# A change to a kernel

A Trainium2 kernel in raw Bass. Each change is traced through the code before it is run; then its result is given, and at the end why.

## The inputs

From the reference program:

~~~python
kernel_name = 'mk_macaron_d1_jaxref_r8_82bf64'
_drawn_inputs = setup_inputs
def setup_inputs(seed: int=0):
    np.random.seed(seed)
    _w = jnp.asarray
    def _L0_attn_setup():
        import jax, jax.numpy as jnp
        import numpy as np
        GAMMA = 0.96875
        H = 128
        B = 4
        L = 256
        key = jax.random.key(seed)
        k0, k1, k2, k3, k4 = jax.random.split(key, 5)
        x = jax.random.normal(k0, (B, L, H), dtype=jnp.float32)
        weight_q = jax.random.normal(k1, (H, H), dtype=jnp.float32) / H
        weight_k = jax.random.normal(k2, (H, H), dtype=jnp.float32) / H
        weight_v = jax.random.normal(k3, (H, H), dtype=jnp.float32) / H
        theta = jax.random.normal(k4, (H,), dtype=jnp.float32) / H
        return {'x': x, 'weight_q': weight_q, 'weight_k': weight_k, 'weight_v': weight_v, 'theta': theta}
    _L0_attn_in = _L0_attn_setup()
    def _L0_ffn_setup():
        import jax, jax.numpy as jnp
        import numpy as np
        B, S, D, H, E, F, K = (2, 128, 128, 16, 8, 512, 2)
        EPS = 1e-05
        def _layernorm(x, g, b):
            mu = jnp.mean(x, axis=-1, keepdims=True)
            var = jnp.mean(jnp.square(x - mu), axis=-1, keepdims=True)
            return (x - mu) * jax.lax.rsqrt(var + EPS) * g + b
        key = jax.random.key(seed)
        ks = jax.random.split(key, 12)
        w = lambda k, shape: jax.random.normal(k, shape, dtype=jnp.float32) * 0.02
        return {'x': jax.random.normal(ks[0], (B, S, D), dtype=jnp.float32), 'ln1_g': jnp.ones((D,), jnp.float32), 'ln1_b': jnp.zeros((D,), jnp.float32), 'ln2_g': jnp.ones((D,), jnp.float32), 'ln2_b': jnp.zeros((D,), jnp.float32), 'Wq': w(ks[1], (D, D)), 'Wk': w(ks[2], (D, D)), 'Wv': w(ks[3], (D, D)), 'Wo': w(ks[4], (D, D)), 'Wg': w(ks[5], (D, E)), 'W1': w(ks[6], (E, D, F)), 'b1': jnp.zeros((E, F), jnp.float32), 'W2': w(ks[7], (E, F, D)), 'b2': jnp.zeros((E, D), jnp.float32)}
    _L0_ffn_in = _L0_ffn_setup()
    _d = {'L0_attn_x': _L0_attn_in['x'], 'L0_attn_weight_q': _L0_attn_in['weight_q'], 'L0_attn_weight_k': _L0_attn_in['weight_k'], 'L0_attn_weight_v': _L0_attn_in['weight_v'], 'L0_attn_theta': _L0_attn_in['theta'], 'L0_ffn_ln1_g': _L0_ffn_in['ln1_g'], 'L0_ffn_ln1_b': _L0_ffn_in['ln1_b'], 'L0_ffn_ln2_g': _L0_ffn_in['ln2_g'], 'L0_ffn_ln2_b': _L0_ffn_in['ln2_b'], 'L0_ffn_Wq': _L0_ffn_in['Wq'], 'L0_ffn_Wk': _L0_ffn_in['Wk'], 'L0_ffn_Wv': _L0_ffn_in['Wv'], 'L0_ffn_Wo': _L0_ffn_in['Wo'], 'L0_ffn_Wg': _L0_ffn_in['Wg'], 'L0_ffn_W1': _L0_ffn_in['W1'], 'L0_ffn_b1': _L0_ffn_in['b1'], 'L0_ffn_W2': _L0_ffn_in['W2'], 'L0_ffn_b2': _L0_ffn_in['b2']}
    _x0 = _d['L0_attn_x']
    _d['L0_attn_x'] = jax.random.normal(jax.random.fold_in(jax.random.key(seed), 1), (4, 1024, 128), dtype=_x0.dtype)
    del _x0
    return _d
def setup_inputs(seed=0):
    import zlib
    import numpy as np
    out = dict(_drawn_inputs(seed))
    spreads = {'L0_ffn_ln1_g': (1.0, 0.6),
     'L0_ffn_ln1_b': (0.0, 0.8),
     'L0_ffn_ln2_g': (1.0, 0.6),
     'L0_ffn_ln2_b': (0.0, 0.737),
     'L0_ffn_b1': (0.0, 0.799),
     'L0_ffn_b2': (0.0, 0.444)}
    factors = {'L0_ffn_Wq': 8.0, 'L0_ffn_Wk': 8.0, 'L0_ffn_Wv': 8.0, 'L0_ffn_Wo': 8.0, 'L0_ffn_W1': 3.011}
    for name, (base, spread) in spreads.items():
        noise = np.random.default_rng([zlib.crc32(name.encode()), seed]).standard_normal(out[name].shape)
        drawn = base * np.exp(spread * noise) if base else spread * noise
        out[name] = jnp.asarray(drawn.astype(out[name].dtype))
    for name, factor in factors.items():
        out[name] = (out[name] * factor).astype(out[name].dtype)
    return out
~~~

## The kernel

This version passes the check below. Parts that the changes do not touch are left out, as marked.

~~~python
from contextlib import ExitStack
import concourse.bass as bass
from concourse import mybir
ALU = mybir.AluOpType
ACT = mybir.ActivationFunctionType
F32 = mybir.dt.float32
I32 = mybir.dt.int32
BF16 = mybir.dt.bfloat16
AX = mybir.AxisListType
P = 128
D = 128
BATCH, SEQ = 4, 1024
TOK = BATCH * SEQ
TILES = TOK // P
CHUNKS = TILES // 4
HEADS, DH = 16, 8
GH = 4
GROUPS = BATCH * HEADS // GH
PAIRS = GH // 2
KT = SEQ // P
ROWS = 64
EXPERTS, FF = 8, 512
FB = FF // P
BLOCKS = EXPERTS * FB
# ... lines 25 to 30 stand in the diff
AT_PLACE, AT_WEIGHT = D, D + 1
CLEARS = 52
# ... lines 33 to 39 stand in the diff
Q_PARTS = (0, 0, 1, 1, 0, 2)
K_PARTS = (0, 1, 0, 1, 2, 0)
MAX_ROW = 8 * len(Q_PARTS)
SCORE_ROWS = MAX_ROW + 3
C_IDENT, C_MASK, C_ROW, C_COL, C_RANK = 0, 128, 256, 384, 385
# ... lines 45 to 51 stand in the diff
C_SPARE = C_DEST + 2 * KT
C_END = C_SPARE + 2 * MOE_TILES
# ... lines 54 to 61 left out
def asides(g):
    jobs = {}
# ... lines 64 to 67 left out
        jobs[3] = ("nm", g, 1)
    if g + 1 < GROUPS:
        jobs[12] = ("nm", g + 1, 0)
    b, gi = mixed_batch(g), g % 4
    if b is not None and gi < 2:
        c = 2 * b + gi
# ... lines 74 to 84 stand in the diff
        order += [(layer, "turn", 0), (layer, "turn", 1)]
        order += [(layer, what, c) for c in range(2) for what in ("k", "q", "v")]
        for g in range(-1, GROUPS):
            jobs = asides(g)
            for s in range(16):
                if g >= 0:
                    order += [(layer, "s", g, s, 0), (layer, "s", g, s, 1)]
                if s in jobs:
# ... lines 93 to 99 stand in the diff
    for layer in range(2):
# ... lines 101 to 108 left out
        order.append((layer, "ctx", GROUPS - 1, 1))
# ... lines 110 to 116 stand in the diff
def m_bank(i):
    return 2 + 2 * (i % 2)
class Chain:
    def __init__(self, eng, sem, apart=None):
        self.eng, self.sem, self.n, self.base, self.apart = eng, sem, 0, 0, apart
    def link(self, ins):
        self.mark(ins)
        self.need()
    def mark(self, ins):
        self.n += 1
        ins.then_inc(self.sem, 1)
    def need(self):
        self.eng.wait_ge(self.sem, self.base + self.n)
        if self.apart and not isinstance(self.base, int):
            self.apart()
# ... lines 132 to 138 left out
def macaron(nc, x_in, small_in, w, out):
    with ExitStack() as ctx:
        def sb(name, shape, dt=F32):
            return ctx.enter_context(nc.sbuf_tensor(name, shape, dt))
        def sem(name):
            return ctx.enter_context(nc.semaphore(name))
        x = sb("x", [P, TILES * D])
        qkv = sb("qkv", [P, 3 * TILES * D])
        cx = qkv[:, 0:TILES * D]
# ... lines 148 to 150 left out
        wqkv_sb, wo_sb, wg_sb, rw_sb, tab = (part[n] for n in ("wqkv", "wo", "wg", "rw", "table"))
        cols = part["cols"]
        ident_b = sb("ident_b", [P, P], BF16)
        st = sb("st", [P, TILES * 6])
        mean = sb("mean", [P, TILES])
        var = sb("var", [P, TILES])
        rstd = sb("rstd", [P, TILES])
        rstd2 = sb("rstd2", [P, TILES])
        shift = sb("shift", [P, TILES])
# ... lines 160 to 166 stand in the diff
        mv2 = sb("mv2", [P, 4, 2])
        rs2 = sb("rs2", [P, 4])
        var2 = sb("var2", [P, 4])
        inverse_root = sb("inverse_root", [P, 4])
        gate = sb("gate", [P, 10, KT, EXPERTS])
        gs = sb("gs", [P, 10, KT])
        pos = sb("pos", [P, KT, EXPERTS])
        before = sb("before", [P, KT, EXPERTS])
        carry = sb("carry", [P, EXPERTS])
        counts = sb("counts", [P, EXPERTS])
        place = sb("place", [P, KT, 2])
        idx = sb("idx", [P, TILES, 2], I32)
        listed = sb("listed", [1, 2, MOE_TILES], I32)
        ones = sb("ones", [P, P])
        wt = [sb(f"wt{i}", [P, W_ROW]) for i in range(NWT)]
        xt = [sb(f"xt{i}", [P, 2, WIDE]) for i in range(NWT)]
# ... lines 183 to 200 left out
        with ExitStack() as phase:
            def at_(name, shape, dt=F32):
                return phase.enter_context(nc.sbuf_tensor(name, shape, dt))
# ... lines 204 to 207 left out
        with ExitStack() as phase:
            def at_(name, shape, dt=F32):
                return phase.enter_context(nc.sbuf_tensor(name, shape, dt))[:, :]
# ... lines 211 to 218 left out
        raw = [qkv[:, 9216 + 512 * i:9728 + 512 * i] for i in range(2)]
# ... lines 220 to 226 stand in the diff
        nm_dram = nc.dram_tensor("nm_scratch", [2, 48, P], BF16, kind="Internal").ap()
        ps = ctx.enter_context(nc.psum_tensor("ps", [P, 8, 512], F32))
        ident = tab[:, C_IDENT:C_IDENT + P]
        x_loaded = [sem(f"x_loaded{i}") for i in range(X_LOADS)]
# ... lines 231 to 237 left out
        s_filled, s_taken = sem("s_filled"), sem("s_taken")
        max_filled, max_taken = sem("max_filled"), sem("max_taken")
# ... lines 240 to 242 left out
        stack_loaded = [sem(f"stack_loaded{i}") for i in range(3)]
        neg_ready, nm_ready, nm_written = sem("neg_ready"), sem("nm_ready"), sem("nm_written")
        nm_stacked = [sem(f"nm_stacked{i}") for i in range(2)]
        x2_ready, x_halved, ln_ready, zn2_ready = (sem("x2_ready"), sem("x_halved"), sem("ln_ready"),
# ... lines 247 to 252 stand in the diff
        xt_loaded = [sem(f"xt_loaded{i}") for i in range(NWT)]
        mx_turned, mx_ready, h_filled, gelu_done, y_filled, my_ready, y_ready = (
            sem("mx_turned"), sem("mx_ready"), sem("h_filled"), sem("gelu_done"), sem("y_filled"),
            sem("my_ready"), sem("y_ready"))
# ... lines 257 to 274 left out
        def _(sp):
# ... lines 276 to 327 left out
            def clear_rows(pieces):
                if pieces[0] == 0:
                    sp.wait_ge(stacks_clear, 1)
                for i in pieces:
                    sp.dma_start(rows_dram.rearrange("(p a) d -> p (a d)", p=P)[:, i * CLEAR:(i + 1) * CLEAR],
# ... lines 333 to 351 stand in the diff
                    for k in range(2):
# ... lines 353 to 373 left out
        def _(pool):
# ... lines 375 to 416 left out
            def split_chunk(layer, c):
                for a, name in ((0, "k"), (1, "q")):
                    pool.wait_ge(s_taken, S_SLOT[layer, name, c] + 1)
                    pool.wait_ge(part_written, 32 * (layer * CHUNKS + c // 2 * 2))
                    parts(pool, chain, left, a, c % 2).then_inc(split_done[a], 1)
            def residual(layer, c):
                n = layer * CHUNKS + c
                for j in range(4):
                    t = 4 * c + j
                    last = pool.tensor_scalar(x2[:, j * D:(j + 1) * D], x[:, t * D:(t + 1) * D], mean[:, t:t + 1],
                                              rstd[:, t:t + 1], ALU.subtract, ALU.mult)
                chain.link(last)
                pool.wait_ge(s_taken, S_SLOT[layer, "wo", c] + 1)
                pool.tensor_tensor(x2, x2, wo_out, ALU.add).then_inc(x2_ready, 1)
                pool.wait_ge(x2_ready, n + 1)
                chain.link(pool.tensor_scalar(wo_out, x2, 0.5, None, ALU.mult))
                xs = x[:, c * 512:(c + 1) * 512]
                pool.tensor_tensor(xs, xs, wo_out, ALU.add).then_inc(x_halved, 1)
            def norm2(layer, c):
                n, b = layer * CHUNKS + c, c // 2
                pool.wait_ge(ln_ready, n + 1)
                chain.link(pool.tensor_scalar(var2[:, :], mv2[:, :, 1], EPS, None, ALU.add))
                chain.link(pool.tensor_tensor(rs2[:, :], var2[:, :], inverse_root[:, :], ALU.pow))
                if layer * BATCH + b >= 2:
                    pool.wait_ge(scattered[b % 2], 16 * 2 * KT * ((layer * BATCH + b) // 2))
                for j in range(4):
                    last = pool.tensor_scalar(zn2[:, b % 2, 0, c % 2 * 4 + j, 0:D], x2[:, j * D:(j + 1) * D],
                                              mv2[:, j, 0:1], rs2[:, j:j + 1], ALU.subtract, ALU.mult)
                last.then_inc(zn2_ready, 1)
                pool.wait_ge(zn2_ready, n + 1)
                some = slice(c % 2 * 4, c % 2 * 4 + 4)
                pool.tensor_copy(zn2[:, b % 2, 1, some, 0:D], zn2[:, b % 2, 0, some, 0:D])
                pool.tensor_scalar(zn2[:, b % 2, :, some, AT_PLACE],
                                   tab[:, C_DEST:C_DEST + 2 * KT].rearrange("p (k t) -> p k t", k=2)[:, :, some],
                                   float(2 * layer * TOK + b), None, ALU.add).then_inc(row_ready, 1)
            def add_before(layer, b):
# ... lines 453 to 458 stand in the diff
                                                  ALU.add))
                pool.tensor_tensor(carry[:, :], before[:, KT - 1, :], gate[:, 8, KT - 1, :],
                                   ALU.add).then_inc(before_ready, 1)
            def scatter(layer, b, tiles):
                pool.wait_ge(placed, layer * BATCH + b + 1)
                pool.wait_ge(row_ready, 2 * (layer * BATCH + b + 1))
                if layer == 0:
                    pool.wait_ge(rows_clear, 16 * CLEARS)
                for t in tiles:
                    for k in range(2):
# ... lines 469 to 476 stand in the diff
                        pool.indirect_dma_start(
                            y_dram, bass.IndirectOffsetOnAxis(ap=goes[n % NY][:, h:h + 1], axis=0),
                            ysb[n % NY][:, h, :], None).then_inc(y_sent[n % NY], 16)
            def attend(layer):
# ... lines 481 to 483 left out
                for g in range(-1, GROUPS):
# ... lines 485 to 501 left out
                    if b is not None and gi == 3:
# ... lines 503 to 513 stand in the diff
                    pool.tensor_tensor(rqd[u].rearrange("p (b t) -> p b t", b=BATCH),
                                       rq[u].rearrange("p (b t) -> p b t", b=BATCH),
                                       tab[:, C_ROW:C_ROW + P].unsqueeze(1).broadcast_to([P, BATCH, P]),
                                       ALU.mult).then_inc(rqd_ready, 1)
# ... lines 518 to 532 left out
        def _(act):
# ... lines 534 to 602 left out
            def attend(layer):
                for g in range(-1, GROUPS):
                    G, jobs = layer * GROUPS + g, asides(g)
                    for s in range(16):
# ... lines 607 to 612 left out
                        for u in range(GH):
# ... lines 614 to 621 left out
                                act.wait_ge(pv_done, step - 2)
# ... lines 623 to 637 stand in the diff
                        act.wait_ge(y_filled, n - 1)
# ... lines 639 to 647 stand in the diff
                std(3)
# ... lines 649 to 689 left out
        def _(dve):
# ... lines 691 to 729 left out
            def context(layer, g, half):
                i = M_SLOT[layer, "ctx", g, half]
                dve.wait_ge(max_filled, i + 1)
                src = ps[:, m_bank(i), :].rearrange("p (t h n) -> p t h n", t=4, h=GH)
                rd = rden[:, half, :].rearrange("p (t h) -> p t h", t=4)
                chain.link(dve.reciprocal(rd, src[:, :, :, DH]))
                tile = (g // 4) * KT + 4 * half
                dst = cx[:, tile * D:(tile + 4) * D].rearrange("p (t n) -> p t n", t=4)
                dve.tensor_tensor(dst[:, :, g % 4 * 32:g % 4 * 32 + 32].rearrange("p t (h n) -> p t h n", h=GH),
                                  src[:, :, :, 0:DH], rd.unsqueeze(3).broadcast_to([P, 4, GH, DH]),
                                  ALU.mult).then_inc(max_taken, 1)
# ... lines 741 to 755 left out
            def attend(layer):
                for g in range(-1, GROUPS):
                    for s in range(16):
# ... lines 759 to 766 left out
                        if s == 4 and g >= 1:
                            context(layer, g - 1, 1)
# ... lines 769 to 781 stand in the diff
                    return
# ... lines 783 to 793 left out
                if gi == 3 and s < 5:
# ... lines 795 to 800 stand in the diff
                return gs[:, i, :].unsqueeze(2).broadcast_to([P, KT, EXPERTS])
            def ln2_stats(layer, c):
                dve.wait_ge(x2_ready, layer * CHUNKS + c + 1)
                for j in range(4):
                    last = dve.bn_stats(st2[:, j, :], x2[:, j * D:(j + 1) * D])
                chain.mark(last)
            def ln2_mean(layer, c):
                chain.need()
                if layer or c:
                    dve.wait_ge(zn2_ready, layer * CHUNKS + c)
                for j in range(4):
                    last = dve.bn_aggr(mv2[:, j, :], st2[:, j, :])
                last.then_inc(ln_ready, 1)
# ... lines 814 to 820 stand in the diff
                    dve.tensor_tensor(gate[:, 1], gate[:, 0], wide(0), ALU.subtract).then_inc(lm_ready, 1)
# ... lines 822 to 874 left out
                elif k in (19, 20):
                    chain.need()
# ... lines 877 to 883 stand in the diff
                    link = dve.tensor_tensor(gate[:, 7], gate[:, 4 if k == 22 else 6], gate[:, 9], ALU.mult)
# ... lines 885 to 887 left out
                else:
                    chain.need()
                    dve.tensor_copy(idx[:, b * KT:(b + 1) * KT, :], place[:, :, :]).then_inc(placed, 1)
# ... lines 891 to 927 stand in the diff
                    n = first + i
# ... lines 929 to 941 stand in the diff
                        dve.wait_ge(y_sent[n % NY], 32 * (n // NY))
# ... lines 943 to 947 left out
                    for h in range(2):
# ... lines 949 to 960 stand in the diff
                        dve.wait_ge(y_loaded[c // 2], 32 * (layer + 1))
                    xs = x[:, :].rearrange("p (b c d) -> p b c d", b=BATCH, c=KT)[:, :, c, :]
# ... lines 963 to 1035 left out
        def _(pe):
            mm = pe.matmul
            def turn4(bank, src):
                for j in range(4):
                    last = pe.transpose(ps[:, bank, j * P:(j + 1) * P], src[:, j * P:(j + 1) * P], ident)
                return last
# ... lines 1042 to 1051 left out
            def aside(layer, job):
# ... lines 1053 to 1097 left out
                elif what == "pre":
                    pe.wait_ge(before_ready, layer * BATCH + job[1] + 1)
                    bank = s_slot(layer, *job)
                    to = ps[:, bank, 0:KT * EXPERTS]
                    mm(to, tab[:, C_EARLIER:C_EARLIER + P], gate[:, 8].rearrange("p t e -> p (t e)"), start=True,
                       stop=False)
# ... lines 1104 to 1109 stand in the diff
                    g, half = job[1:]
# ... lines 1111 to 1120 left out
            def score(layer, g, s, u):
                G = layer * GROUPS + g
# ... lines 1123 to 1165 left out
            def attend(layer):
# ... lines 1167 to 1186 left out
                            turn_context(layer, g, 0)
# ... lines 1188 to 1214 stand in the diff
                def down(i):
                    n = first + i
                    pe.wait_ge(gelu_done, FB * (n + 1))
                    if n >= 2:
# ... lines 1219 to 1238 stand in the diff
                    pe.wait_ge(rz_ready, c + 1)
# ... lines 1240 to 1293 left out
def constants():
# ... lines 1295 to 1302 left out
    t[:, C_RANK:C_RANK + EXPERTS] = EXPERTS - np.arange(EXPERTS)
# ... lines 1304 to 1309 stand in the diff
    t[:, C_SPARE:C_SPARE + 2 * MOE_TILES] = (1 + 4 * TOK + SLOTS * np.arange(MOE_TILES)[None, :, None]
# ... lines 1311 to 1342 left out
~~~

## The check

Each version is built for the chip and then run in the instruction-level simulator with its race detector on. The run must end, and the outputs must be finite and agree with the reference within bounds. A version can fail by a data race, a semaphore race, a deadlock, NaN or inf, wrong values, a read of memory that it has not written, or a refusal by the build. The simulator fills memory that was never written with NaN and refuses most reads of bytes that still belong to an earlier tile.

## Change 1, to the kernel above

~~~diff
--- before.py
+++ after.py
@@ -25,6 +25,8 @@
 X_LOADS = 4
 SLOTS = 256
 MOE_TILES = (2 * TOK + EXPERTS * (SLOTS - 1)) // SLOTS
+EARLY = -(-(2 * (TOK - SEQ) - EXPERTS * (SLOTS - 1)) // SLOTS)
+REST = MOE_TILES - EARLY
 REGION = TOK
 ROOM = EXPERTS * REGION + MOE_TILES * SLOTS
 WIDE = D + 2
@@ -33,7 +35,7 @@
 CLEAR = ROOM * WIDE // P // CLEARS
 W_B1, W_B2, W_ROW = 2 * FF, 2 * FF + FB, 2 * FF + FB + D
 NWT = 5
-NY = 4
+NY = 8
 EPS = 1e-5
 SCALE = float(DH) ** -0.5
 GAMMA = 0.96875
@@ -45,7 +47,8 @@
 C_EARLIER = C_RANK + EXPERTS
 C_BASE = C_EARLIER + P
 C_STEPS = C_BASE + EXPERTS
-C_UPTO = C_STEPS + REGION // SLOTS
+C_FULL = C_STEPS + REGION // SLOTS
+C_UPTO = C_FULL + REGION // SLOTS
 C_TILE = C_UPTO + EXPERTS * EXPERTS
 C_FIRST = C_TILE + MOE_TILES
 C_DEST = C_FIRST + MOE_TILES
@@ -74,11 +77,18 @@
         jobs.update({0: ("cx", c), 2: ("wo", c), 13: ("zt", c), 15: ("lg", c)})
     if b is not None and gi == 2:
         jobs[13] = ("pre", b)
+    if g == GROUPS - 1:
+        jobs[1] = ("cnt",)
+        jobs[14] = ("cx", CHUNKS - 2)
     return jobs
 def mixed_batch(g):
     return g // 4 - 1 if g >= 4 else None
-TAIL = (("cx", CHUNKS - 2), ("cx", CHUNKS - 1), ("wo", CHUNKS - 2), ("wo", CHUNKS - 1), ("zt", CHUNKS - 2),
-        ("zt", CHUNKS - 1), ("lg", CHUNKS - 2), ("lg", CHUNKS - 1), ("pre", BATCH - 1), ("cnt",))
+LAST = CHUNKS - 1
+LATE = (("wo", LAST - 1), ("cx", LAST), ("wo", LAST), ("zt", LAST - 1), ("lg", LAST - 1), ("zt", LAST),
+        ("lg", LAST), ("pre", BATCH - 1), ("cnt",))
+LATE_AT = {0: LATE[2:3], 1: LATE[3:4], 2: LATE[4:5], 3: LATE[5:6], 4: LATE[6:7], 7: LATE[7:9]}
+def late(layer, job):
+    return layer * len(LATE) + LATE.index(job)
 def score_slots():
     order = []
     for layer in range(2):
@@ -93,7 +103,6 @@
                     order.append((layer,) + jobs[s])
                 if g >= 0:
                     order += [(layer, "s", g, s, 2), (layer, "s", g, s, 3)]
-        order += [(layer,) + job for job in TAIL]
     return {key: i for i, key in enumerate(order)}
 def max_slots():
     order = []
@@ -110,7 +119,7 @@
     return {key: i for i, key in enumerate(order)}
 S_SLOT = score_slots()
 M_SLOT = max_slots()
-S_LAST = [S_SLOT[layer, "cnt"] + 1 for layer in range(2)]
+S_LAST = [S_SLOT[layer, "s", GROUPS - 1, 15, 3] + 1 for layer in range(2)]
 M_LAST = [M_SLOT[layer, "ctx", GROUPS - 1, 1] + 1 for layer in range(2)]
 def s_bank(i):
     return RING[i % len(RING)]
@@ -160,7 +169,7 @@
         sd = sb("sd", [P, TILES])
         ta = sb("ta", [P, TILES])
         tb = sb("tb", [P, TILES])
-        wo_out, x2 = (sb(n, [P, 512])[:, :] for n in ("wo_out", "x2"))
+        wo_out, x2, x2b = (sb(n, [P, 512])[:, :] for n in ("wo_out", "x2", "x2b"))
         cxt, mtf = ([sb(f"{n}{i}", [P, 512])[:, :] for i in range(2)] for n in ("cxt", "mtf"))
         zn2 = sb("zn2", [P, 2, 2, KT, WIDE])
         st2 = sb("st2", [P, 4, 6])
@@ -220,7 +229,7 @@
         left = qkv[:, 10240:10752]
         az = [qkv[:, 10752 + 512 * i:11264 + 512 * i] for i in range(2)]
         y_sb = qkv[:, 0:2 * TILES * D].rearrange("p (k c n) -> p k c n", k=2, c=KT)
-        plan = qkv[0:1, 6144:6144 + 8 * MOE_TILES * EXPERTS].rearrange("o (a n) -> o a n", a=8)
+        plan = qkv[0:1, 6144:6144 + 9 * MOE_TILES * EXPERTS].rearrange("o (a n) -> o a n", a=9)
         rows_dram = nc.dram_tensor("rows_scratch", [ROOM, WIDE], F32, kind="Internal").ap()
         y_dram = nc.dram_tensor("y_scratch", [1 + 2 * 2 * TOK + MOE_TILES * SLOTS, D], F32, kind="Internal").ap()
         part_dram = nc.dram_tensor("part_scratch", [2, BATCH, 2, 3, P, SEQ], BF16, kind="Internal").ap()
@@ -247,6 +256,8 @@
                                                    sem("zn2_ready"))
         lm_ready, ex_ready, chosen, before_ready, placed = (sem("lm_ready"), sem("ex_ready"), sem("chosen"),
                                                             sem("before_ready"), sem("placed"))
+        late_filled, root_ready, copied = sem("late_filled"), sem("root_ready"), sem("copied")
+        late_taken = [sem(f"late_taken{i}") for i in range(2)]
         scattered = [sem(f"scattered{i}") for i in range(2)]
         list_ready, rows_clear, row_ready = sem("list_ready"), sem("rows_clear"), sem("row_ready")
         wt_loaded = [sem(f"wt_loaded{i}") for i in range(NWT)]
@@ -333,19 +344,23 @@
                                  wt[0][:, 0:CLEAR]).then_inc(rows_clear, 16)
             def mix(layer):
                 first = layer * MOE_TILES
-                sp.wait_ge(list_ready, layer + 1)
+                sp.wait_ge(list_ready, 2 * layer + 1)
                 def row_of(i):
                     return sp.value_load(listed[0:1, 1, i:i + 1], min_val=0, max_val=ROOM - SLOTS)
                 def load(i):
                     n = first + i
                     if n >= NWT:
                         sp.wait_ge(y_ready, n - NWT + 1)
+                    if i == EARLY:
+                        sp.wait_ge(list_ready, 2 * layer + 2)
                     e = sp.value_load(listed[0:1, 0, i:i + 1], min_val=0, max_val=EXPERTS - 1)
                     sp.dma_start(wt[n % NWT][:, :], w[bass.ds(e, 1), :, :].rearrange("o p n -> (o p) n")
                                  ).then_inc(wt_loaded[n % NWT], 16)
                     if i == 0:
-                        for half in range(2):
-                            sp.wait_ge(scattered[half], 16 * 2 * KT * (layer * BATCH // 2 + BATCH // 2))
+                        sp.wait_ge(scattered[0], 16 * 2 * KT * (2 * layer + 2))
+                        sp.wait_ge(scattered[1], 16 * 2 * KT * (2 * layer + 1))
+                    if i == EARLY:
+                        sp.wait_ge(scattered[1], 16 * 2 * KT * (2 * layer + 2))
                     sp.dma_start(xt[n % NWT][:, :, :], rows_dram[bass.ds(row_of(i), SLOTS), :].rearrange(
                         "(p h) d -> p h d", h=2)).then_inc(xt_loaded[n % NWT], 16)
                 def load_sums(o):
@@ -453,6 +468,8 @@
                 pool.wait_ge(chosen, layer * BATCH + b + 1)
                 if b:
                     pool.wait_ge(s_filled, S_SLOT[layer, "pre", b - 1] + 1)
+                if b == BATCH - 1:
+                    pool.wait_ge(s_filled, S_SLOT[layer, "cnt"] + 1)
                 chain.link(pool.tensor_copy(before[:, 0, :], carry[:, :]))
                 for t in range(1, KT):
                     chain.link(pool.tensor_tensor(before[:, t, :], before[:, t - 1, :], gate[:, 8, t - 1, :],
@@ -469,8 +486,25 @@
                         pool.indirect_dma_start(
                             rows_dram, bass.IndirectOffsetOnAxis(ap=idx[:, b * KT + t, k:k + 1], axis=0),
                             zn2[:, b % 2, k, t, :], None).then_inc(scattered[b % 2], 16)
+            def root(layer, c):
+                n = layer * CHUNKS + c
+                pool.wait_ge(ln_ready, n + 1)
+                pool.wait_ge(zn2_ready, n)
+                chain.link(pool.tensor_scalar(var2[:, :], mv2[:, :, 1], EPS, None, ALU.add))
+                pool.tensor_tensor(rs2[:, :], var2[:, :], inverse_root[:, :], ALU.pow).then_inc(root_ready, 1)
             def send(layer):
+                b = BATCH - 1
+                root(layer, LAST - 1)
+                root(layer, LAST)
+                pool.tensor_scalar(zn2[:, b % 2, :, :, AT_PLACE],
+                                   tab[:, C_DEST:C_DEST + 2 * KT].rearrange("p (k t) -> p k t", k=2),
+                                   float(2 * layer * TOK + b), None, ALU.add).then_inc(row_ready, 2)
                 for i in range(MOE_TILES):
+                    if i == 5:
+                        add_before(layer, b)
+                    if i == 6:
+                        pool.wait_ge(copied, 2 * (layer + 1))
+                        scatter(layer, b, range(KT))
                     n = layer * MOE_TILES + i
                     pool.wait_ge(y_ready, n + 1)
                     for h in range(2):
@@ -503,11 +537,6 @@
                         scatter(layer, b, range(KT // 2, KT))
                     if chunk_of(g + 1) is not None:
                         normed(layer, chunk_of(g + 1))
-                for c in (CHUNKS - 2, CHUNKS - 1):
-                    residual(layer, c)
-                    norm2(layer, c)
-                add_before(layer, BATCH - 1)
-                scatter(layer, BATCH - 1, range(KT))
             def retain():
                 def one(c, u):
                     pool.wait_ge(rq_ready, c + 1)
@@ -623,15 +652,38 @@
                             act.activation(pbuf[:, step % 3, u, :], ps[:, s_bank(i), :], ACT.Exp,
                                            scale=SCALE).then_inc(s_taken, 1)
                 keep_context(layer, GROUPS - 1, 1)
-                for job in TAIL:
-                    if job[0] == "pre":
-                        expo(layer, BATCH - 1)
-                    aside(layer, job)
+            def late_aside(layer, job):
+                i = late(layer, job)
+                act.wait_ge(late_filled, i + 1)
+                bank = ps[:, i % 2, :]
+                what = job[0]
+                if what == "cx":
+                    ins = act.activation(cxt[job[1] % 2], bank, ACT.Copy)
+                elif what == "zt":
+                    ins = act.activation(mtf[job[1] % 2], bank, ACT.Identity, scale=cols[:, 2:3], bias=cols[:, 3:4])
+                elif what == "lg":
+                    half = job[1] % 2
+                    act.wait_ge(lm_ready, layer * BATCH + BATCH - 1)
+                    ins = act.activation(gate[:, 0, 4 * half:4 * half + 4, :],
+                                         bank[:, 0:4 * EXPERTS].rearrange("p (t e) -> p t e", t=4), ACT.Copy)
+                elif what == "pre":
+                    ins = act.activation(pos[:, :, :], bank[:, 0:KT * EXPERTS].rearrange("p (t e) -> p t e", t=KT),
+                                         ACT.Copy)
+                else:
+                    ins = act.activation(counts[:, :], bank[:, 0:EXPERTS], ACT.Copy)
+                ins.then_inc(late_taken[i % 2], 1)
+            def copy_rows(layer, c):
+                b, some = BATCH - 1, slice(c % 2 * 4, c % 2 * 4 + 4)
+                act.wait_ge(zn2_ready, layer * CHUNKS + c + 1)
+                act.activation(zn2[:, b % 2, 1, some, 0:D], zn2[:, b % 2, 0, some, 0:D], ACT.Copy).then_inc(copied, 1)
             def expo(layer, b):
                 act.wait_ge(lm_ready, layer * BATCH + b + 1)
                 act.activation(gate[:, 2, :, :], gate[:, 1, :, :], ACT.Exp).then_inc(ex_ready, 1)
             def mix(layer):
+                late_aside(layer, ("cx", LAST))
                 for i in range(MOE_TILES):
+                    if i == 6:
+                        expo(layer, BATCH - 1)
                     n = layer * MOE_TILES + i
                     act.wait_ge(wt_loaded[n % NWT], 16 * (n // NWT + 1))
                     if n >= 2:
@@ -639,9 +691,14 @@
                     for f in range(FB):
                         if f % 2 == 0:
                             act.wait_ge(h_filled, 2 * n + f // 2 + 1)
-                        act.activation(mh[n % 2][:, f, :], ps[:, 2 * (n % 2) + f // 2, f % 2 * SLOTS:f % 2 * SLOTS + SLOTS],
+                        act.activation(mh[n % 2][:, f, :], ps[:, 2 + 2 * (n % 2) + f // 2, f % 2 * SLOTS:f % 2 * SLOTS + SLOTS],
                                        ACT.Gelu_apprx_tanh, bias=wt[n % NWT][:, W_B1 + f:W_B1 + f + 1]
                                        ).then_inc(gelu_done, 1)
+                    for job in LATE_AT.get(i, ()):
+                        if job[0] != "wo":
+                            late_aside(layer, job)
+                    if i in (1, 3):
+                        copy_rows(layer, LAST - 1 if i == 1 else LAST)
             def retain():
                 act.wait_ge(theta_z, 1)
                 act.activation(cols[:, 6:7], cols[:, 5:6], ACT.Exp).then_inc(theta_e, 1)
@@ -769,13 +826,6 @@
                         if s == 12 and g >= 0:
                             context(layer, g, 0)
                         mix_early(layer, g, s)
-                context(layer, GROUPS - 1, 1)
-                for c in (CHUNKS - 2, CHUNKS - 1):
-                    ln2_stats(layer, c)
-                    ln2_mean(layer, c)
-                for k in range(GATE_STEPS):
-                    gate_step(layer, BATCH - 1, k)
-                list_tiles(layer)
             def mix_early(layer, g, s):
                 b, gi = mixed_batch(g), g % 4
                 if b is None:
@@ -795,6 +845,63 @@
                     gate_step(layer, b, 22 + s)
                 if gi == 2 and s == 15:
                     gate_step(layer, b, 21)
+                if g == GROUPS - 1 and s == 6:
+                    list_early(layer)
+                if g == GROUPS - 1 and s in (8, 9):
+                    centred(layer, LAST - 9 + s)
+            wide_x = {LAST - 1: x2, LAST: x2b}
+            def centred(layer, c):
+                dve.wait_ge(zn2_ready, layer * CHUNKS + LAST - 1)
+                for j in range(4):
+                    t = 4 * c + j
+                    last = dve.tensor_scalar(wide_x[c][:, j * D:(j + 1) * D], x[:, t * D:(t + 1) * D],
+                                             mean[:, t:t + 1], rstd[:, t:t + 1], ALU.subtract, ALU.mult)
+                if c == LAST:
+                    chain.mark(last)
+            def residual(layer, c):
+                i = late(layer, ("wo", c))
+                if c == LAST - 1:
+                    chain.need()
+                dve.wait_ge(late_filled, i + 1)
+                wide = wide_x[c]
+                ins = dve.tensor_tensor(wide, wide, ps[:, i % 2, :], ALU.add)
+                ins.then_inc(late_taken[i % 2], 1)
+                dve.wait_ge(late_taken[i % 2], i // 2 + 1)
+                for j in range(4):
+                    last = dve.bn_stats(st2[:, j, :], wide[:, j * D:(j + 1) * D])
+                chain.link(last)
+                for j in range(4):
+                    last = dve.bn_aggr(mv2[:, j, :], st2[:, j, :])
+                last.then_inc(ln_ready, 1)
+                xs = x[:, c * 512:(c + 1) * 512]
+                dve.scalar_tensor_tensor(out=xs, in0=wide, scalar=0.5, in1=xs, op0=ALU.mult,
+                                         op1=ALU.add).then_inc(x_halved, 1)
+            def rows_out(layer, c):
+                b = BATCH - 1
+                dve.wait_ge(root_ready, 2 * layer + c - LAST + 2)
+                dve.wait_ge(ln_ready, layer * CHUNKS + c + 1)
+                if c == LAST - 1:
+                    dve.wait_ge(scattered[b % 2], 16 * 2 * KT * (2 * layer + 1))
+                for j in range(4):
+                    last = dve.tensor_scalar(zn2[:, b % 2, 0, c % 2 * 4 + j, 0:D], wide_x[c][:, j * D:(j + 1) * D],
+                                             mv2[:, j, 0:1], rs2[:, j:j + 1], ALU.subtract, ALU.mult)
+                last.then_inc(zn2_ready, 1)
+            def late_work(layer, i):
+                b = BATCH - 1
+                if i == 0:
+                    residual(layer, LAST - 1)
+                if i == 1:
+                    rows_out(layer, LAST - 1)
+                    residual(layer, LAST)
+                if i == 2:
+                    rows_out(layer, LAST)
+                steps = {4: (0, 2), 5: (2, 9), 6: (9, 17), 7: (17, 21), 8: (21, 27)}
+                for k in range(*steps.get(i, (0, 0))):
+                    gate_step(layer, b, k)
+                if i == 8:
+                    list_counts(layer)
+                if i == 9:
+                    list_rest(layer)
             rank = tab[:, C_RANK:C_RANK + EXPERTS].unsqueeze(1).broadcast_to([P, KT, EXPERTS])
             base = tab[:, C_BASE:C_BASE + EXPERTS].unsqueeze(1).broadcast_to([P, KT, EXPERTS])
             def wide(i):
@@ -814,7 +921,12 @@
             def gate_step(layer, b, k):
                 n = layer * BATCH + b
                 if k == 0:
-                    dve.wait_ge(s_taken, S_SLOT[layer, "lg", 2 * b + 1] + 1)
+                    if b < BATCH - 1:
+                        dve.wait_ge(s_taken, S_SLOT[layer, "lg", 2 * b + 1] + 1)
+                    else:
+                        for c in (LAST - 1, LAST):
+                            j = late(layer, ("lg", c))
+                            dve.wait_ge(late_taken[j % 2], j // 2 + 1)
                     link = dve.tensor_reduce(gs[:, 0, :], gate[:, 0], AX.X, ALU.max)
                 elif k == 1:
                     chain.need()
@@ -877,7 +989,11 @@
                     link = dve.scalar_tensor_tensor(out=zn2[:, b % 2, k - 19, :, AT_WEIGHT], in0=gs[:, 2 * k - 36, :],
                                                     scalar=0.5, in1=gs[:, 6, :], op0=ALU.mult, op1=ALU.mult)
                 elif k == 21:
-                    dve.wait_ge(s_taken, S_SLOT[layer, "pre", b] + 1)
+                    if b < BATCH - 1:
+                        dve.wait_ge(s_taken, S_SLOT[layer, "pre", b] + 1)
+                    else:
+                        j = late(layer, ("pre", b))
+                        dve.wait_ge(late_taken[j % 2], j // 2 + 1)
                     link = dve.tensor_tensor(gate[:, 9], pos[:, :, :], base, ALU.add)
                 elif k in (22, 24):
                     chain.need()
@@ -891,37 +1007,61 @@
                     return
                 chain.mark(link)
             GATE_STEPS = 27
-            def list_tiles(layer):
-                e, m = EXPERTS, MOE_TILES
-                dve.wait_ge(s_taken, S_SLOT[layer, "cnt"] + 1)
-                per = REGION // SLOTS
-                c = counts[0:1, :].unsqueeze(2).broadcast_to([1, e, per])
-                steps = tab[0:1, C_STEPS:C_STEPS + per].unsqueeze(1).broadcast_to([1, e, per])
-                upto = tab[0:1, C_UPTO:C_UPTO + e * e].rearrange("o (a b) -> o a b", a=e)
+            e = EXPERTS
+            per = REGION // SLOTS
+            upto = tab[0:1, C_UPTO:C_UPTO + e * e].rearrange("o (a b) -> o a b", a=e)
+            over = plan[:, 0, 0:e * per].rearrange("o (a b) -> o a b", a=e)
+            n_of, ends, used = plan[:, 1, 0:e], plan[:, 2, 0:e], plan[:, 8, 0:e]
+            part_n = plan[:, 3, 0:e * e].rearrange("o (a b) -> o a b", a=e)
+            to_do, ahead, low = plan[:, 6, 64:64 + e], plan[:, 6, 80:80 + e], plan[:, 7, 64:64 + e]
+            def tiles_of(first_step, compare):
+                chain.link(dve.tensor_tensor(over, counts[0:1, :].unsqueeze(2).broadcast_to([1, e, per]),
+                                             tab[0:1, first_step:first_step + per].unsqueeze(1)
+                                             .broadcast_to([1, e, per]), compare))
+                chain.link(dve.tensor_reduce(n_of, over, AX.X, ALU.add))
+            def running(n):
+                chain.link(dve.tensor_tensor(part_n, upto, n.unsqueeze(1).broadcast_to([1, e, e]), ALU.mult))
+                chain.link(dve.tensor_reduce(ends, part_n, AX.X, ALU.add))
+            def expert_rows(m, skip):
                 tile = tab[0:1, C_TILE:C_TILE + m]
-                first = tab[0:1, C_FIRST:C_FIRST + m]
-                over = plan[:, 0, 0:e * per].rearrange("o (a b) -> o a b", a=e)
-                n, ends = plan[:, 1, 0:e], plan[:, 2, 0:e]
-                part_n = plan[:, 3, 0:e * e].rearrange("o (a b) -> o a b", a=e)
                 past = plan[:, 4, 0:m * (e - 1)].rearrange("o (i a) -> o i a", i=m)
                 gone = plan[:, 5, 0:m * (e - 1)].rearrange("o (i a) -> o i a", i=m)
                 expert, row = plan[:, 6, 0:m], plan[:, 7, 0:m]
-                chain.link(dve.tensor_tensor(over, c, steps, ALU.is_gt))
-                chain.link(dve.tensor_reduce(n, over, AX.X, ALU.add))
-                chain.link(dve.tensor_tensor(part_n, upto, n.unsqueeze(1).broadcast_to([1, e, e]), ALU.mult))
-                chain.link(dve.tensor_reduce(ends, part_n, AX.X, ALU.add))
                 chain.link(dve.tensor_tensor(past, ends[:, 0:e - 1].unsqueeze(1).broadcast_to([1, m, e - 1]),
                                              tile.unsqueeze(2).broadcast_to([1, m, e - 1]), ALU.is_le))
-                chain.link(dve.tensor_reduce(expert, past, AX.X, ALU.add))
-                chain.link(dve.tensor_tensor(gone, past, n[:, 0:e - 1].unsqueeze(1).broadcast_to([1, m, e - 1]),
+                dve.tensor_reduce(expert, past, AX.X, ALU.add)
+                chain.link(dve.tensor_tensor(gone, past, skip[:, 0:e - 1].unsqueeze(1).broadcast_to([1, m, e - 1]),
                                              ALU.mult))
                 chain.link(dve.tensor_reduce(row, gone, AX.X, ALU.add))
-                chain.link(dve.scalar_tensor_tensor(out=row, in0=row, scalar=-float(SLOTS), in1=first, op0=ALU.mult,
-                                                    op1=ALU.add))
+                chain.link(dve.scalar_tensor_tensor(out=row, in0=row, scalar=-float(SLOTS),
+                                                    in1=tab[0:1, C_FIRST:C_FIRST + m], op0=ALU.mult, op1=ALU.add))
                 chain.link(dve.scalar_tensor_tensor(out=row, in0=expert, scalar=float(REGION), in1=row,
                                                     op0=ALU.mult, op1=ALU.add))
-                dve.tensor_copy(listed[:, 0, :], expert)
-                dve.tensor_copy(listed[:, 1, :], row).then_inc(list_ready, 1)
+                return expert, row
+            def list_early(layer):
+                dve.wait_ge(s_taken, S_SLOT[layer, "cnt"] + 1)
+                tiles_of(C_FULL, ALU.is_ge)
+                running(n_of)
+                expert, row = expert_rows(EARLY, n_of)
+                dve.tensor_copy(listed[:, 0, 0:EARLY], expert)
+                dve.tensor_copy(listed[:, 1, 0:EARLY], row).then_inc(list_ready, 1)
+                chain.link(dve.tensor_tensor(low, ends, n_of, ALU.subtract))
+                dve.tensor_scalar(low, low, float(EARLY), None, ALU.min)
+                chain.link(dve.tensor_scalar(ends, ends, float(EARLY), None, ALU.min))
+                chain.link(dve.tensor_tensor(used, ends, low, ALU.subtract))
+            def list_counts(layer):
+                j = late(layer, ("cnt",))
+                dve.wait_ge(late_taken[j % 2], j // 2 + 1)
+                tiles_of(C_STEPS, ALU.is_gt)
+                dve.tensor_tensor(ahead[:, 0:e - 1], n_of[:, 0:e - 1], used[:, 1:e], ALU.subtract)
+                chain.link(dve.tensor_tensor(to_do, n_of, used, ALU.subtract))
+                running(to_do)
+            def list_rest(layer):
+                expert, row = expert_rows(REST, ahead)
+                chain.link(dve.scalar_tensor_tensor(out=row, in0=used[:, 0:1].broadcast_to([1, REST]),
+                                                    scalar=float(SLOTS), in1=row, op0=ALU.mult, op1=ALU.add))
+                dve.tensor_copy(listed[:, 0, EARLY:MOE_TILES], expert)
+                dve.tensor_copy(listed[:, 1, EARLY:MOE_TILES], row).then_inc(list_ready, 1)
             def mix(layer):
                 first = layer * MOE_TILES
                 def take_turned(i):
@@ -929,13 +1069,13 @@
                     dve.wait_ge(mx_turned, n + 1)
                     if n >= 2:
                         dve.wait_ge(h_filled, 2 * n - 2)
-                    dve.tensor_scalar(mx[n % 2][:, :], ps[:, 6 + n % 2, 0:SLOTS], cols[:, 2:3], cols[:, 3:4],
+                    dve.tensor_scalar(mx[n % 2][:, :], ps[:, 2 + 2 * (n % 2), 0:SLOTS], cols[:, 2:3], cols[:, 3:4],
                                       ALU.mult, ALU.add).then_inc(mx_ready, 1)
                 def take_down(i):
                     n = first + i
                     dve.wait_ge(y_filled, n + 1)
                     chain.link(dve.tensor_tensor(
-                        my[n % 2][:, :, :], ps[:, 4 + n % 2, 0:SLOTS].rearrange("p (h d) -> p h d", h=2),
+                        my[n % 2][:, :, :], ps[:, 6 + n % 2, 0:SLOTS].rearrange("p (h d) -> p h d", h=2),
                         wt[n % NWT][:, W_B2:W_B2 + D].unsqueeze(1).broadcast_to([P, 2, D]), ALU.add))
                     dve.nop(nofuse=True).then_inc(my_ready, 1)
                     if n >= NY:
@@ -949,12 +1089,14 @@
                         last = dve.tensor_scalar(ysb[n % NY][:, h, :], my[n % 2][:, h, :],
                                                  xt[n % NWT][:, h, AT_WEIGHT:AT_WEIGHT + 1], None, ALU.mult)
                     last.then_inc(y_ready, 1)
+                context(layer, GROUPS - 1, 1)
                 take_turned(0)
                 for i in range(MOE_TILES + 1):
                     if i + 1 < MOE_TILES:
                         take_turned(i + 1)
                     if i >= 1:
                         take_down(i - 1)
+                    late_work(layer, i)
                 dve.wait_ge(x_halved, CHUNKS * (layer + 1))
                 for c in range(KT):
                     if c % 2 == 0:
@@ -1104,6 +1246,7 @@
                     mm(to, ones[:, :], before[:, :, :].rearrange("p t e -> p (t e)"), start=False,
                        stop=True).then_inc(s_filled, 1)
                 elif what == "cnt":
+                    pe.wait_ge(before_ready, layer * BATCH + BATCH - 1)
                     bank = s_slot(layer, *job)
                     mm(ps[:, bank, 0:EXPERTS], ones[:, :], carry[:, :], start=True, stop=True).then_inc(s_filled, 1)
                 else:
@@ -1188,27 +1331,67 @@
                 for s in (14, 15):
                     for part in range(2):
                         weigh(layer, GROUPS - 1, s, part)
+                pe.wait_ge(s_taken, S_LAST[layer])
+                late_aside(layer, ("wo", LAST - 1))
                 turn_context(layer, GROUPS - 1, 1)
-                for job in TAIL:
-                    aside(layer, job)
+                late_aside(layer, ("cx", LAST))
+            def late_aside(layer, job):
+                i = late(layer, job)
+                if i >= 2:
+                    pe.wait_ge(late_taken[i % 2], i // 2)
+                bank, what = i % 2, job[0]
+                if what == "cx":
+                    c = job[1]
+                    pe.wait_ge(max_taken, M_SLOT[layer, "ctx", GROUPS - 1, 1] + 1)
+                    last = turn4(bank, cx[:, c * 512:(c + 1) * 512])
+                elif what == "wo":
+                    c = job[1]
+                    if c == LAST:
+                        j = late(layer, ("cx", c))
+                        pe.wait_ge(late_taken[j % 2], j // 2 + 1)
+                    else:
+                        pe.wait_ge(s_taken, S_SLOT[layer, "cx", c] + 1)
+                    for j in range(4):
+                        last = mm(ps[:, bank, j * P:(j + 1) * P], cxt[c % 2][:, j * P:(j + 1) * P], wo_sb[:, :],
+                                  start=True, stop=True)
+                elif what == "zt":
+                    c = job[1]
+                    pe.wait_ge(zn2_ready, layer * CHUNKS + c + 1)
+                    for j in range(4):
+                        last = pe.transpose(ps[:, bank, j * P:(j + 1) * P],
+                                            zn2[:, c // 2 % 2, 0, c % 2 * 4 + j, 0:D], ident)
+                elif what == "lg":
+                    c = job[1]
+                    j = late(layer, ("zt", c))
+                    pe.wait_ge(late_taken[j % 2], j // 2 + 1)
+                    for j in range(4):
+                        last = mm(ps[:, bank, j * EXPERTS:(j + 1) * EXPERTS], mtf[c % 2][:, j * P:(j + 1) * P],
+                                  wg_sb[:, :], start=True, stop=True)
+                elif what == "pre":
+                    pe.wait_ge(before_ready, layer * BATCH + BATCH)
+                    to = ps[:, bank, 0:KT * EXPERTS]
+                    mm(to, tab[:, C_EARLIER:C_EARLIER + P], gate[:, 8].rearrange("p t e -> p (t e)"), start=True,
+                       stop=False)
+                    last = mm(to, ones[:, :], before[:, :, :].rearrange("p t e -> p (t e)"), start=False, stop=True)
+                else:
+                    last = mm(ps[:, bank, 0:EXPERTS], ones[:, :], carry[:, :], start=True, stop=True)
+                last.then_inc(late_filled, 1)
             def mix(layer):
                 first = layer * MOE_TILES
                 def turn_in(i):
                     n = first + i
                     pe.wait_ge(xt_loaded[n % NWT], 16 * (n // NWT + 1))
                     if n >= 2:
-                        pe.wait_ge(mx_ready, n - 1)
+                        pe.wait_ge(gelu_done, FB * (n - 1))
                     for h in range(2):
-                        last = pe.transpose(ps[:, 6 + n % 2, h * P:(h + 1) * P], xt[n % NWT][:, h, 0:D], ident)
+                        last = pe.transpose(ps[:, 2 + 2 * (n % 2), h * P:(h + 1) * P], xt[n % NWT][:, h, 0:D], ident)
                     last.then_inc(mx_turned, 1)
                 def up(i):
                     n = first + i
                     pe.wait_ge(mx_ready, n + 1)
                     pe.wait_ge(wt_loaded[n % NWT], 16 * (n // NWT + 1))
-                    if n >= 2:
-                        pe.wait_ge(gelu_done, FB * (n - 1))
                     for f in range(FB):
-                        last = mm(ps[:, 2 * (n % 2) + f // 2, f % 2 * SLOTS:f % 2 * SLOTS + SLOTS],
+                        last = mm(ps[:, 2 + 2 * (n % 2) + f // 2, f % 2 * SLOTS:f % 2 * SLOTS + SLOTS],
                                   wt[n % NWT][:, f * P:(f + 1) * P], mx[n % 2][:, :], start=True, stop=True)
                         if f % 2:
                             last.then_inc(h_filled, 1)
@@ -1219,20 +1402,21 @@
                         pe.wait_ge(my_ready, n - 1)
                     for h in range(2):
                         for f in range(FB):
-                            last = mm(ps[:, 4 + n % 2, h * D:(h + 1) * D], mh[n % 2][:, f, h * P:(h + 1) * P],
+                            last = mm(ps[:, 6 + n % 2, h * D:(h + 1) * D], mh[n % 2][:, f, h * P:(h + 1) * P],
                                       wt[n % NWT][:, FF + f * P:FF + (f + 1) * P], start=(f == 0),
                                       stop=(f == FB - 1))
                     last.then_inc(y_filled, 1)
-                pe.wait_ge(s_taken, S_LAST[layer])
                 pe.wait_ge(max_taken, M_LAST[layer])
                 turn_in(0)
                 for i in range(MOE_TILES + 1):
+                    if i < MOE_TILES:
+                        up(i)
                     if i + 1 < MOE_TILES:
                         turn_in(i + 1)
-                    if i < MOE_TILES:
-                        up(i)
                     if i >= 1:
                         down(i - 1)
+                    for job in LATE_AT.get(i, ()):
+                        late_aside(layer, job)
             def retain():
                 pe.wait_ge(x_final, TILES)
                 def turn_z(c, u, first=False):
@@ -1304,6 +1488,7 @@
     t[:, C_EARLIER:C_EARLIER + P] = i[:, None] < i[None, :]
     t[:, C_BASE:C_BASE + EXPERTS] = REGION * np.arange(EXPERTS)
     t[:, C_STEPS:C_STEPS + REGION // SLOTS] = SLOTS * np.arange(REGION // SLOTS)
+    t[:, C_FULL:C_FULL + REGION // SLOTS] = SLOTS * np.arange(1, REGION // SLOTS + 1)
     t[:, C_UPTO:C_UPTO + EXPERTS * EXPERTS] = np.tril(np.ones((EXPERTS, EXPERTS))).reshape(-1)
     t[:, C_TILE:C_TILE + MOE_TILES] = np.arange(MOE_TILES)
     t[:, C_FIRST:C_FIRST + MOE_TILES] = SLOTS * np.arange(MOE_TILES)
~~~

### Trace

1. The hunks, in order.
- Constants: EARLY and REST are new, NY goes from 4 to 8, and the table gains C_FULL.
- Slots: group 15 gains jobs[1] = ("cnt",) and jobs[14] = ("cx", 6). TAIL gives way to LATE and LATE_AT, and S_LAST becomes the last score.
- Buffers and semaphores: x2b is added, plan has 9 rows, and late_filled, late_taken[2], root_ready and copied are new.
- SP: two list_ready stages and split waits on scattered.
- Pool: root is new, send takes on add_before and scatter for batch 3, and the end of attend loses residual and norm2 for chunks 6 and 7.
- ACT: late_aside, copy_rows, an expo inside mix, and hidden banks moved to 2..5.
- DVE: centred, residual, rows_out, late_work, split lists, moved banks; the end of attend is removed.
- PE: late_aside in banks 0 and 1, and a new order in mix.
- constants(): the C_FULL row.

2. Sizes. MOE_TILES = 10232 // 256 = 39. EARLY = ceil(4104 / 256) = 17, and REST = 22. plan ends at 6144 + 9·312 = 8952, below raw at 9216. `over` takes 8·16 = 128 of a row's 312 columns. `to_do` and `ahead` sit at 64..72 and 80..88 of row 6, beyond expert's 22. The slices fit. What else lives in qkv[0, 6144:8952] during group 15 is not printed, so that part stays open.

3. Early counts. For group 15, mixed_batch gives 2. "pre" for batch 2 is at group 14, s = 13. "cnt" at group 15, s = 1 has `pe.wait_ge(before_ready, layer * BATCH + BATCH - 1)`, which is 3 in layer 0, so carry holds batches 0..2. Could batch 3 overwrite carry too soon? add_before for b = 3 has `pool.wait_ge(s_filled, S_SLOT[layer, "cnt"] + 1)`. That closes it.

4. Late banks. LATE has nine jobs, and layer 1 starts at index 9, which is odd. Does the parity break the counts? Index 9 uses bank 1 and waits late_taken[1] >= 4; layer 0's indices 1, 3, 5 and 7 supply four. Index 10 uses bank 0 and waits late_taken[0] >= 5, supplied by 0, 2, 4, 6 and 8. Both DVE and ACT increment late_taken, but each refill of a bank waits for the previous take, so the increments are ordered. Banks 0 and 1 are entered after `pe.wait_ge(s_taken, S_LAST[layer])`; turn_in(0) into bank 2 comes after `pe.wait_ge(max_taken, M_LAST[layer])`.

5. First trips of mix in layer 0. ACT takes cx 7 first. PE does up(0), turn_in(1), then wo 7, which waits for that copy. DVE does take_turned(0) and take_turned(1), then residual(6), which waits late_filled >= 1, filled in attend. Pool's root(6) waits ln_ready >= 7 from that residual and zn2_ready >= 6 from norm2(5). DVE's rows_out(6) waits root_ready >= 1. PE's zt 6 at i = 1 waits zn2_ready >= 7, and DVE reaches it after take_turned(2) and take_down(0), both supplied earlier on PE. No cycle appears.

6. Middle trips. lg 7 is at PE i = 4; DVE's gate step 0 is at i = 4 and waits late_taken for lg 6 and lg 7. ACT's expo precedes its gelu of trip 6, and DVE at i = 5 needs no gelu(6). Pool's add_before at i = 5 waits for chosen; its scatter at i = 6 waits for placed, produced at DVE i = 8. Until then take_down reaches n = 7, and `if n >= NY` with NY = 8 asks nothing of Pool in layer 0. list_rest at i = 9 supplies tiles from 17 onward. Layer 0 closes on these lines.

7. Shared statistics. root(7) rewrites rs2 only after zn2_ready >= 7, which rows_out(6) gives. residual(7) rewrites mv2 after rows_out(6), which itself waited root_ready, so Pool's read of mv2 is past. centred writes x2 after zn2_ready >= 6, the end of norm2(5)'s reads. No race here.

8. Some of the semaphores that the removed tail used to advance, each checked over a layer.
- ln_ready: `last.then_inc(ln_ready, 1)` in the new residual; 6 + 2 = 8.
- x_halved: the scalar_tensor_tensor increments it; 6 + 2 = 8.
- zn2_ready: rows_out increments it; 8.
- row_ready: `.then_inc(row_ready, 2)` in send; 8.
- before_ready and scattered: add_before and scatter for batch 3 moved into send; complete.
- x2_ready: the only printed increment is Pool's `pool.tensor_tensor(x2, x2, wo_out, ALU.add).then_inc(x2_ready, 1)`. Are chunks 6 and 7 still counted?

9. Following x2_ready. Asides give c = 2b + gi with gi < 2 and b = 0..2, hence chunks 0..5. The removed loop `for c in (CHUNKS - 2, CHUNKS - 1): residual(layer, c)` made the other two Pool calls. The new DVE residual ends its add with `ins.then_inc(late_taken[i % 2], 1)`, and afterwards increments only the chain's semaphore, ln_ready and x_halved. Layer 0 therefore leaves x2_ready at 6, where it used to leave 8.

10. Layer 1, chunk 0. Pool's residual has n = 8, increments x2_ready to 7, and then runs `pool.wait_ge(x2_ready, n + 1)`, a wait for 9. The next increment lies after this wait on the same queue. DVE's ln2_stats has `dve.wait_ge(x2_ready, layer * CHUNKS + c + 1)`, also 9. Neither is met.

11. Could a left-out line supply the two missing counts? The diff shows every alteration, so unseen lines are those of the passing code. There, Pool's eight residual calls per layer exactly match the waits 1..8 and 9..16 on x2_ready. An additional increment would have let those waits pass before the add they guard. Could the value be reset between layers? The waits use `layer * CHUNKS + c`, a running count, as do `layer * MOE_TILES` and S_SLOT[layer, ...]. Nothing printed clears it.

12. What then stops. Pool never does norm2 for chunk 0 of layer 1, so zn2_ready remains at 8, and PE's "zt" aside for that chunk has no rows. DVE stands in ln2_stats. The Trainium skill's page on debugging hangs names an unsatisfiable set of semaphore waits as a usual cause of a kernel-level hang.

13. Weighing. Four further ysb buffers take about 4 KiB, and x2b with small index buffers about 2 KiB; the total cannot be formed. The plan region's other users in group 15 are unseen, so a race there is only possible. The x2_ready shortfall holds on every schedule: layer 0 gives 6, and layer 1's first residual waits for 9 with 7 reached. The forecast is a hang in the second layer.

Verdict before the run: it deadlocks (chance of passing: 4 in 100).

### Result

The version deadlocked.

~~~text
DeadlockException: Deadlock detected!
simulate(): machine quiescent with 50 timeline(s) still parked — deadlock:
  core 0 I-10048: parked on SemWait { wait: SyncWait { sync_type: semaphore, id: 117, ant_name: Some("s_filled"), wait_mode: sem_ge_imm, wait_value: Some(1439), wait_reg: None }, receive_overhead_ns: 8 }
  core 0 I-15262: parked on SemWait { wait: SyncWait { sync_type: semaphore, id: 134, ant_name: Some("x2_ready"), wait_mode: sem_ge_imm, wait_value: Some(9), wait_reg: None }, receive_overhead_ns: 7 }
  core 0 I-2151: parked on SemWait { wait: SyncWait { sync_type: semaphore, id: 123, ant_name: Some("k_split"), wait_mode: sem_ge_imm, wait_value: Some(13), wait_reg: None }, receive_overhead_ns: 0 }
[cut]
~~~

## Trying a fix

Steps 9 and 10 found this fault. The message's I-15262 is parked on `x2_ready` with `wait_value: Some(9)`, the first such wait of layer 1. The parked waits for `s_filled` 1439 and `k_split` 13 likely only follow from it; the rest is cut.

~~~diff
--- before.py
+++ after.py
@@ -868,4 +868,5 @@
                 ins.then_inc(late_taken[i % 2], 1)
                 dve.wait_ge(late_taken[i % 2], i // 2 + 1)
+                dve.nop(nofuse=True).then_inc(x2_ready, 1)
                 for j in range(4):
                     last = dve.bn_stats(st2[:, j, :], wide[:, j * D:(j + 1) * D])
~~~

Each new DVE residual now counts once, after its add has completed, so a layer leaves 8 again and layer 1's first add makes 9. The two increments follow `centred`, which waits for norm2(5) and so for Pool's wait for 6, and precede layer 1's increments, so they should not race. Layer 1's late banks, NY counts and shared statistics recount correctly; a hidden race on unprinted users of the plan region or an SBUF row remains the main risk. Chance of passing: 80 in 100.

The patched version passed the check.

The run confirms that the forecast's counts close: each layer adds 8 to `x2_ready`, with no race or second fault found; the patched version was not run on a chip. It cures the fault and gives up no overlap or part of the change: the only waits printed on the two new counts are layer 1's. The `nop` could also stand in `rows_out`, once per chunk (not run). The link from `x2_ready` to the `s_filled` and `k_split` waits rests on left-out lines.

## Why change 1 failed

The rule comes from the code: `x2_ready` is a running count over both layers, and a wait written as `layer * CHUNKS + c + 1` assumes `CHUNKS` increments per layer. Before the change Pool's `residual` ran for all eight chunks and supplied them, so when two of the adds move to DVE, their increments have to be kept, on DVE or elsewhere, or every wait on the count has to be rewritten for six per layer.

A chip would be harmed too (not run): nothing can supply the count, and the Trainium skill's page on debugging hangs lists an unsatisfiable semaphore wait as a cause of hangs.

The trace in hindsight. The forecast was right, by the real cause. Steps 8 to 10 decided it, and they hold. Recounted: 39 tiles, 17 early and 22 late, a plan end of 8952, and late counts of 4 and 5 at layer 1's first two indices.

Steps 9 and 11 rest partly on left-out lines: Pool's calls for chunks 0 to 5 and the absence of another increment. The results support both.

The open doubt of steps 2 and 13, other users of the plan region in group 15, was not settled by the deadlock. The patched version keeps the same plan lines and passed with the race detector on. The space total is settled for the build, since the failing version ran.

To carry over. When part of a loop's work moves to another engine and its calls are removed, list every semaphore those calls incremented. Recompute each wait that multiplies a per-layer count, starting with the first wait of the second layer.
